# Scheduled filler matmuls on the tensor engine, added to the timetable as a new kind of row

A Trainium2 kernel in raw Bass, reviewed for correctness before it was run.

## The reference

~~~python
import numpy as np
import jax
import jax.numpy as jnp
def _softmax(x, axis=-1):
    return jax.nn.softmax(x, axis=axis)
def _gelu(x):
    return jax.nn.gelu(x, approximate=True)
def _silu(x):
    return jax.nn.silu(x)
def _sigmoid(x):
    return jax.nn.sigmoid(x)
def _layernorm(x, axis=-1, eps=1e-05):
    m = jnp.mean(x, axis=axis, keepdims=True)
    v = jnp.var(x, axis=axis, keepdims=True)
    return (x - m) / jnp.sqrt(v + eps)
def _scatter_add(tgt, idx, src, axis=0):
    return tgt.at[idx].add(src)
def _segment_sum(src, seg, n):
    return jax.ops.segment_sum(src, seg, n)
kernel_name = 'mk_hybrid_d1_jaxref_r8_52dbc0'
def setup_inputs(seed: int=0):
    np.random.seed(seed)
    _w = jnp.asarray
    def _L0_attn_a_setup():
        import jax, jax.numpy as jnp
        import numpy as np
        DIM = 128
        N_HEADS = 16
        HEAD_DIM = DIM // N_HEADS
        WINDOW = 32
        STRIDE = 64
        PATTERN = 'combined'
        def _sparse_mask(T):
            rows = jnp.arange(T)[:, None]
            cols = jnp.arange(T)[None, :]
            causal = cols <= rows
            sliding = causal & (cols >= rows - WINDOW + 1)
            strided = causal & ((rows - cols) % STRIDE == 0)
            if PATTERN == 'sliding':
                return sliding
            if PATTERN == 'strided':
                return strided
            return sliding | strided
        key = jax.random.key(seed)
        kx, kq, kk, kv, ko = jax.random.split(key, 5)
        s = 1.0 / np.sqrt(DIM)
        return {'x': jax.random.normal(kx, (1, 512, DIM), dtype=jnp.float32), 'Wq': jax.random.normal(kq, (DIM, DIM), dtype=jnp.float32) * s, 'Wk': jax.random.normal(kk, (DIM, DIM), dtype=jnp.float32) * s, 'Wv': jax.random.normal(kv, (DIM, DIM), dtype=jnp.float32) * s, 'Wo': jax.random.normal(ko, (DIM, DIM), dtype=jnp.float32) * s}
    _L0_attn_a_in = _L0_attn_a_setup()
    def _L0_attn_b_setup():
        import jax, jax.numpy as jnp
        from jax import lax
        import numpy as np
        D_MODEL = 128
        D_STATE = 16
        D_CONV = 4
        EXPAND = 2
        D_INNER = EXPAND * D_MODEL
        DT_RANK = -(-D_MODEL // 16)
        BATCH, SEQLEN = (2, 128)
        def _mamba_block(x, ln_g, ln_b, W_in, conv_w, conv_b, W_xp, W_dt, b_dt, A_log, D_param, W_out, res_scale):
            B, L, D = x.shape
            E, N, K, R = (D_INNER, D_STATE, D_CONV, DT_RANK)
            mu = jnp.mean(x, axis=-1, keepdims=True)
            var = jnp.mean(jnp.square(x - mu), axis=-1, keepdims=True)
            xn = (x - mu) * lax.rsqrt(var + 1e-05) * ln_g + ln_b
            xz = jnp.einsum('bld,de->ble', xn, W_in)
            u, z = jnp.split(xz, 2, axis=-1)
            uc = u.transpose(0, 2, 1)
            conv = lax.conv_general_dilated(uc, conv_w[:, None, :], window_strides=(1,), padding=[(K - 1, 0)], feature_group_count=E, dimension_numbers=('NCH', 'OIH', 'NCH'))
            u2 = jax.nn.silu(conv + conv_b[None, :, None]).transpose(0, 2, 1)
            x_dbl = jnp.einsum('ble,er->blr', u2, W_xp)
            dt_lo, Bm, Cm = (x_dbl[..., :R], x_dbl[..., R:R + N], x_dbl[..., R + N:])
            dt = jax.nn.softplus(jnp.einsum('blr,re->ble', dt_lo, W_dt) + b_dt)
            A = -jnp.exp(A_log)
            def step(h, inp):
                dt_t, B_t, C_t, u_t = inp
                dA = jnp.exp(dt_t[..., None] * A)
                h = dA * h + (dt_t * u_t)[..., None] * B_t[:, None, :]
                y_t = jnp.einsum('ben,bn->be', h, C_t)
                return (h, y_t)
            h0 = jnp.zeros((B, E, N), x.dtype)
            xs = (dt.transpose(1, 0, 2), Bm.transpose(1, 0, 2), Cm.transpose(1, 0, 2), u2.transpose(1, 0, 2))
            _, ys = lax.scan(step, h0, xs)
            y = ys.transpose(1, 0, 2) + u2 * D_param
            y = y * jax.nn.silu(z)
            out = jnp.einsum('ble,ed->bld', y, W_out)
            return x + res_scale * out
        key = jax.random.key(seed)
        ks = jax.random.split(key, 12)
        s_in = 1.0 / np.sqrt(D_MODEL)
        s_e = 1.0 / np.sqrt(D_INNER)
        s_r = 1.0 / np.sqrt(DT_RANK)
        x = jax.random.normal(ks[0], (BATCH, SEQLEN, D_MODEL), jnp.float32)
        ln_g = jnp.ones((D_MODEL,), jnp.float32)
        ln_b = jnp.zeros((D_MODEL,), jnp.float32)
        W_in = jax.random.normal(ks[1], (D_MODEL, 2 * D_INNER), jnp.float32) * s_in
        conv_w = jax.random.normal(ks[2], (D_INNER, D_CONV), jnp.float32) * (1.0 / np.sqrt(D_CONV))
        conv_b = jnp.zeros((D_INNER,), jnp.float32)
        W_xp = jax.random.normal(ks[3], (D_INNER, DT_RANK + 2 * D_STATE), jnp.float32) * s_e
        W_dt = jax.random.normal(ks[4], (DT_RANK, D_INNER), jnp.float32) * s_r
        dt = jnp.exp(jax.random.uniform(ks[5], (D_INNER,)) * (np.log(0.1) - np.log(0.001)) + np.log(0.001))
        b_dt = dt + jnp.log(-jnp.expm1(-dt))
        A_log = jnp.log(jnp.broadcast_to(jnp.arange(1, D_STATE + 1, dtype=jnp.float32), (D_INNER, D_STATE)))
        D_param = jnp.ones((D_INNER,), jnp.float32)
        W_out = jax.random.normal(ks[6], (D_INNER, D_MODEL), jnp.float32) * s_e
        res_scale = jnp.ones((1,), jnp.float32)
        return dict(x=x, ln_g=ln_g, ln_b=ln_b, W_in=W_in, conv_w=conv_w, conv_b=conv_b, W_xp=W_xp, W_dt=W_dt, b_dt=b_dt, A_log=A_log, D_param=D_param, W_out=W_out, res_scale=res_scale)
    _L0_attn_b_in = _L0_attn_b_setup()
    def _L0_ffn_setup():
        import jax, jax.numpy as jnp
        import numpy as np
        import math
        D_IN = 128
        FEATURES = (512, 512, 128)
        BATCH, SEQ = (8, 256)
        def _conn_dense(kernel_bool, x):
            w = jnp.where(kernel_bool, jnp.float32(1.0), jnp.float32(-1.0))
            return x @ w
        key = jax.random.key(seed)
        kx, kk0, kk1, kk2 = jax.random.split(key, 4)
        x = jax.random.normal(kx, (BATCH, SEQ, D_IN), dtype=jnp.float32)
        k0 = jax.random.randint(kk0, (2 * D_IN, FEATURES[0]), 0, 2).astype(jnp.bool_)
        k1 = jax.random.randint(kk1, (FEATURES[0], FEATURES[1]), 0, 2).astype(jnp.bool_)
        k2 = jax.random.randint(kk2, (FEATURES[1], FEATURES[2]), 0, 2).astype(jnp.bool_)
        s0 = jnp.asarray(1.0 / math.sqrt(2 * D_IN), dtype=jnp.float32)
        s1 = jnp.asarray(1.0 / math.sqrt(FEATURES[0]), dtype=jnp.float32)
        s2 = jnp.asarray(1.0 / math.sqrt(FEATURES[1]), dtype=jnp.float32)
        return {'x': x, 'k0': k0, 'k1': k1, 'k2': k2, 's0': s0, 's1': s1, 's2': s2}
    _L0_ffn_in = _L0_ffn_setup()
    _d = {'L0_attn_a_x': _L0_attn_a_in['x'], 'L0_attn_a_Wq': _L0_attn_a_in['Wq'], 'L0_attn_a_Wk': _L0_attn_a_in['Wk'], 'L0_attn_a_Wv': _L0_attn_a_in['Wv'], 'L0_attn_a_Wo': _L0_attn_a_in['Wo'], 'L0_attn_b_ln_g': _L0_attn_b_in['ln_g'], 'L0_attn_b_ln_b': _L0_attn_b_in['ln_b'], 'L0_attn_b_W_in': _L0_attn_b_in['W_in'], 'L0_attn_b_conv_w': _L0_attn_b_in['conv_w'], 'L0_attn_b_conv_b': _L0_attn_b_in['conv_b'], 'L0_attn_b_W_xp': _L0_attn_b_in['W_xp'], 'L0_attn_b_W_dt': _L0_attn_b_in['W_dt'], 'L0_attn_b_b_dt': _L0_attn_b_in['b_dt'], 'L0_attn_b_A_log': _L0_attn_b_in['A_log'], 'L0_attn_b_D_param': _L0_attn_b_in['D_param'], 'L0_attn_b_W_out': _L0_attn_b_in['W_out'], 'L0_attn_b_res_scale': _L0_attn_b_in['res_scale'], 'L0_ffn_k0': _L0_ffn_in['k0'], 'L0_ffn_k1': _L0_ffn_in['k1'], 'L0_ffn_k2': _L0_ffn_in['k2'], 'L0_ffn_s0': _L0_ffn_in['s0'], 'L0_ffn_s1': _L0_ffn_in['s1'], 'L0_ffn_s2': _L0_ffn_in['s2']}
    _x0 = _d['L0_attn_a_x']
    _d['L0_attn_a_x'] = jax.random.normal(jax.random.fold_in(jax.random.key(seed), 1), (4, 1024, 128), dtype=_x0.dtype)
    del _x0
    return _d
def reference(L0_attn_a_x, L0_attn_a_Wq, L0_attn_a_Wk, L0_attn_a_Wv, L0_attn_a_Wo, L0_attn_b_ln_g, L0_attn_b_ln_b, L0_attn_b_W_in, L0_attn_b_conv_w, L0_attn_b_conv_b, L0_attn_b_W_xp, L0_attn_b_W_dt, L0_attn_b_b_dt, L0_attn_b_A_log, L0_attn_b_D_param, L0_attn_b_W_out, L0_attn_b_res_scale, L0_ffn_k0, L0_ffn_k1, L0_ffn_k2, L0_ffn_s0, L0_ffn_s1, L0_ffn_s2):
    def _L0_attn_a_ref(x, Wq, Wk, Wv, Wo):
        import jax, jax.numpy as jnp
        import numpy as np
        DIM = 128
        N_HEADS = 16
        HEAD_DIM = DIM // N_HEADS
        WINDOW = 32
        STRIDE = 64
        PATTERN = 'combined'
        def _sparse_mask(T):
            rows = jnp.arange(T)[:, None]
            cols = jnp.arange(T)[None, :]
            causal = cols <= rows
            sliding = causal & (cols >= rows - WINDOW + 1)
            strided = causal & ((rows - cols) % STRIDE == 0)
            if PATTERN == 'sliding':
                return sliding
            if PATTERN == 'strided':
                return strided
            return sliding | strided
        B, T, C = x.shape
        scale = HEAD_DIM ** (-0.5)
        def split_heads(t):
            return t.reshape(B, T, N_HEADS, HEAD_DIM).transpose(0, 2, 1, 3)
        Q = split_heads(jnp.einsum('btc,dc->btd', x, Wq))
        K = split_heads(jnp.einsum('btc,dc->btd', x, Wk))
        V = split_heads(jnp.einsum('btc,dc->btd', x, Wv))
        scores = jnp.einsum('bhqd,bhkd->bhqk', Q, K) * scale
        mask = _sparse_mask(T)
        scores = jnp.where(mask[None, None], scores, -jnp.inf)
        attn = jax.nn.softmax(scores, axis=-1)
        attn = jnp.nan_to_num(attn, nan=0.0)
        out = jnp.einsum('bhqk,bhkd->bhqd', attn, V)
        out = out.transpose(0, 2, 1, 3).reshape(B, T, C)
        return jnp.einsum('btc,dc->btd', out, Wo)
    def _L0_attn_b_ref(x, ln_g, ln_b, W_in, conv_w, conv_b, W_xp, W_dt, b_dt, A_log, D_param, W_out, res_scale):
        import jax, jax.numpy as jnp
        from jax import lax
        import numpy as np
        D_MODEL = 128
        D_STATE = 16
        D_CONV = 4
        EXPAND = 2
        D_INNER = EXPAND * D_MODEL
        DT_RANK = -(-D_MODEL // 16)
        BATCH, SEQLEN = (2, 128)
        def _mamba_block(x, ln_g, ln_b, W_in, conv_w, conv_b, W_xp, W_dt, b_dt, A_log, D_param, W_out, res_scale):
            B, L, D = x.shape
            E, N, K, R = (D_INNER, D_STATE, D_CONV, DT_RANK)
            mu = jnp.mean(x, axis=-1, keepdims=True)
            var = jnp.mean(jnp.square(x - mu), axis=-1, keepdims=True)
            xn = (x - mu) * lax.rsqrt(var + 1e-05) * ln_g + ln_b
            xz = jnp.einsum('bld,de->ble', xn, W_in)
            u, z = jnp.split(xz, 2, axis=-1)
            uc = u.transpose(0, 2, 1)
            conv = lax.conv_general_dilated(uc, conv_w[:, None, :], window_strides=(1,), padding=[(K - 1, 0)], feature_group_count=E, dimension_numbers=('NCH', 'OIH', 'NCH'))
            u2 = jax.nn.silu(conv + conv_b[None, :, None]).transpose(0, 2, 1)
            x_dbl = jnp.einsum('ble,er->blr', u2, W_xp)
            dt_lo, Bm, Cm = (x_dbl[..., :R], x_dbl[..., R:R + N], x_dbl[..., R + N:])
            dt = jax.nn.softplus(jnp.einsum('blr,re->ble', dt_lo, W_dt) + b_dt)
            A = -jnp.exp(A_log)
            def step(h, inp):
                dt_t, B_t, C_t, u_t = inp
                dA = jnp.exp(dt_t[..., None] * A)
                h = dA * h + (dt_t * u_t)[..., None] * B_t[:, None, :]
                y_t = jnp.einsum('ben,bn->be', h, C_t)
                return (h, y_t)
            h0 = jnp.zeros((B, E, N), x.dtype)
            xs = (dt.transpose(1, 0, 2), Bm.transpose(1, 0, 2), Cm.transpose(1, 0, 2), u2.transpose(1, 0, 2))
            _, ys = lax.scan(step, h0, xs)
            y = ys.transpose(1, 0, 2) + u2 * D_param
            y = y * jax.nn.silu(z)
            out = jnp.einsum('ble,ed->bld', y, W_out)
            return x + res_scale * out
        return _mamba_block(x, ln_g, ln_b, W_in, conv_w, conv_b, W_xp, W_dt, b_dt, A_log, D_param, W_out, res_scale)
    def _L0_ffn_ref(x, k0, k1, k2, s0, s1, s2):
        import jax, jax.numpy as jnp
        import numpy as np
        import math
        D_IN = 128
        FEATURES = (512, 512, 128)
        BATCH, SEQ = (8, 256)
        def _conn_dense(kernel_bool, x):
            w = jnp.where(kernel_bool, jnp.float32(1.0), jnp.float32(-1.0))
            return x @ w
        h = jnp.concatenate([x, -x], axis=-1)
        h = s0 * _conn_dense(k0, h)
        h = jax.nn.relu(h) * 2
        h = s1 * _conn_dense(k1, h)
        h = jax.nn.relu(h) * 2
        h = s2 * _conn_dense(k2, h)
        return h
    x = L0_attn_a_x
    x = x + _L0_attn_a_ref(_layernorm(x, axis=-1), L0_attn_a_Wq, L0_attn_a_Wk, L0_attn_a_Wv, L0_attn_a_Wo)
    x = x + _L0_ffn_ref(_layernorm(x, axis=-1), L0_ffn_k0, L0_ffn_k1, L0_ffn_k2, L0_ffn_s0, L0_ffn_s1, L0_ffn_s2)
    x = x + _L0_attn_b_ref(_layernorm(x, axis=-1), L0_attn_b_ln_g, L0_attn_b_ln_b, L0_attn_b_W_in, L0_attn_b_conv_w, L0_attn_b_conv_b, L0_attn_b_W_xp, L0_attn_b_W_dt, L0_attn_b_b_dt, L0_attn_b_A_log, L0_attn_b_D_param, L0_attn_b_W_out, L0_attn_b_res_scale)
    x = x + _L0_ffn_ref(_layernorm(x, axis=-1), L0_ffn_k0, L0_ffn_k1, L0_ffn_k2, L0_ffn_s0, L0_ffn_s1, L0_ffn_s2)
    return x
_drawn_inputs = setup_inputs
def setup_inputs(seed=0):
    import zlib
    import numpy as np
    out = dict(_drawn_inputs(seed))
    spreads = {'L0_attn_b_ln_g': (1.0, 0.574),
     'L0_attn_b_ln_b': (0.0, 0.587),
     'L0_attn_b_conv_b': (0.0, 0.8),
     'L0_attn_b_D_param': (1.0, 0.6)}
    factors = {'L0_attn_b_W_dt': 3.376, 'L0_attn_b_b_dt': 3.887, 'L0_attn_b_A_log': 3.241}
    for name, (base, spread) in spreads.items():
        noise = np.random.default_rng([zlib.crc32(name.encode()), seed]).standard_normal(out[name].shape)
        drawn = base * np.exp(spread * noise) if base else spread * noise
        out[name] = jnp.asarray(drawn.astype(out[name].dtype))
    for name, factor in factors.items():
        out[name] = (out[name] * factor).astype(out[name].dtype)
    return out
~~~

## The kernel before

This version passed the check below.

Parts that the change does not touch are left out, as marked.

~~~python
from contextlib import ExitStack
import numpy as np
import concourse.bass as bass
from concourse import mybir
F32 = mybir.dt.float32
BF16 = mybir.dt.bfloat16
F16 = mybir.dt.float16
U8 = mybir.dt.uint8
ALU = mybir.AluOpType
ACT = mybir.ActivationFunctionType
AX = mybir.AxisListType
NB, T, C, NH, HD = 4, 1024, 128, 16, 8
E2, NS, KC, RK = 2, 16, 4, 8
EPS = 1e-5
NEG = -1e30
TABLES = "natural_log_exp_and_others"
CONST, NCONST = {}, 0
for _name, _n in (("ident", 128), ("qmask", 4), ("csel", 56), ("one8", 1)):
    CONST[_name] = (NCONST, _n)
    NCONST += _n
W2 = {"al": (0, 32), "wx": (32, 82), "wo": (114, 128), "vec": (242, 10)}
NW2 = 252
def constants():
    out = np.zeros((128, NCONST), np.float32)
    def put(name, a):
        at, n = CONST[name]
        out[: a.shape[0], at:at + n] = a.reshape(a.shape[0], n)
    p = np.arange(128)
    put("ident", np.eye(128, dtype=np.float32))
    put("qmask", ((p[:, None] // 8 % 4 == np.arange(4)[None, :]) * float(HD) ** -0.5).astype(np.float32))
    put("csel", (np.arange(56)[None, :] == 24 + p[:, None] % 8).astype(np.float32))
    put("one8", (p == RK).astype(np.float32))
    return out
def masks_rows():
# ... lines 35 to 40 left out
    return np.tile(np.concatenate([first, win, win, stride], 1), (4, 1)).astype(np.float32)
PAD = 64
GROUPS = [(1, g) for g in range(4)] + [(0, g) for g in range(4)]
UNITS = [(kind, g, kk) for kind, g in GROUPS for kk in range(2 if kind else 4)]
NU = len(UNITS)
def group_of(u):
    return u // 2 if u < 8 else 4 + (u - 8) // 4
NM, NR = 2 * NB, 32
NCORE = NM * NR
def channels(r):
    return r // 16, r % 4, r % 16 // 4
DRIVEN_P = [0, 1, 5, 9, 13, 17, 21, 25, 29]
# ... lines 53 to 56 left out
FFN_ORDER = [(0, 1, 0), (0, 1, 1), (1, 1, 0), (1, 1, 1), (0, 2, 0), (0, 2, 1), (2, 1, 0), (2, 1, 1), (1, 2, 1), (3, 1, 0), (1, 2, 0), (3, 1, 1), (2, 2, 0), (2, 2, 1), (3, 2, 0), (3, 2, 1)]
FFN_AT = {f: i for i, f in enumerate(FFN_ORDER)}
BATCHES = [(b,) for b in range(NB)]
HALVES = [(m,) for m in range(NM)]
BATCH_HALVES = [(b, h) for b in range(NB) for h in range(2)]
BLOCKS = [(m, eb) for m in range(NM) for eb in range(2)]
GROUPS_OF = [(b, g) for b in range(NB) for g in range(8)]
UNITS_OF = [(b, u) for b in range(NB) for u in range(NU)]
FAR_OF = [(b, u) for b in range(NB) for u in range(8)]
JOINS = [(b, g) for b in range(NB) for g in range(4)]
PASSES = [(f,) for f in FFN_ORDER]
LAYERS = [(f, mo) for f in FFN_ORDER for mo in range(4)]
CORE = [(u,) for u in range(NCORE)]
PAIRS = CORE[::2]
FOURS = [(k,) for k in range(NCORE // 4)]
STEPS = [
# ... lines 73 to 75 left out
    (BATCHES, 'aap_p akp_p store_d'),
    (BATCH_HALVES, 'aln_p aln_s aln_t ano_s aqk_s aqk_t'),
    (GROUPS_OF, 'afar_v aval_s aval_t'),
    (UNITS_OF, 'aown_s apv_t asc_s asc_t asc_v atr_s atr_t'),
    (PASSES, 'fl3_t fl3_v fln_p fln_s fln_t fln_v flo_v fno_s'),
    (LAYERS, 'fl1_s fl1_t fl1_v fl2_s fl2_t'),
# ... lines 82 to 93 left out
PLACES = {
# ... lines 95 to 101 left out
    "aln_s": [1029, 1125, 6970, 7027, 23212, 23392, 42850, 43831],
    "aln_t": [952, 1038, 6888, 6945, 23105, 23307, 42766, 43750],
    "aln_v": [2223, 5336, 5583, 5693, 30850, 39196],
    "an_s": [1082],
    "ano_s": [773, 942, 3368, 5759, 15174, 16091, 33838, 40340],
    "aown_s": [2320, 2595, 2885, 3132, 3455, 4025, 4268, 4510, 4753, 4996, 5239, 5482, 5844, 6067, 6312, 6620, 7079, 7846, 7880, 9573, 9870,
# ... lines 108 to 111 left out
        62930, 63388, 64912],
    "apv_t": [2243, 2486, 2810, 3055, 3322, 3948, 4191, 4433, 4676, 4919, 5162, 5405, 5747, 5990, 6235, 6543, 7002, 7430, 7804, 9496, 9793,
        9981, 11843, 12156, 12907, 13150, 13473, 14327, 16139, 16437, 16625, 17219, 17653, 18092, 18722, 19350, 19880, 20807, 21059,
        21462, 21653, 22099, 22656, 22998, 23364, 23670, 24032, 24598, 29382, 29835, 30859, 31435, 32183, 32576, 33269, 33878, 35270,
# ... lines 116 to 118 left out
    "aqk_s": [1306, 1401, 10250, 10594, 24057, 24584, 43259, 44806],
    "aqk_t": [1092, 1282, 10034, 10283, 23843, 24295, 42980, 44589],
    "aqm_s": [10977, 11154, 12183, 13204, 14139, 16461, 18132, 20809, 25365, 25662, 27721, 30077, 31288, 32601, 35642, 37500, 45272, 45580,
        46428, 48569, 49667, 51356, 55772, 57665],
    "aqm_v": [1579, 1702, 2111, 2700, 3805, 4386, 5088, 6151],
    "asc_s": [1988, 2184, 2538, 2800, 2996, 3692, 3817, 4171, 4375, 4647, 4898, 5103, 5348, 5595, 5952, 6174, 6530, 6727, 7097, 7896, 7953,
# ... lines 125 to 128 left out
        60991, 62873, 63169],
    "asc_t": [1702, 1817, 2132, 2402, 2712, 3002, 3500, 3836, 4079, 4322, 4565, 4808, 5051, 5293, 5611, 5879, 6121, 6405, 6750, 7172, 7562,
        8935, 9657, 9846, 11571, 11707, 12772, 13119, 13625, 13840, 15579, 16319, 16489, 17083, 17517, 17956, 18586, 19214, 19553, 20648,
        20933, 21294, 21514, 21960, 22520, 22862, 23171, 23534, 26945, 27211, 28936, 29649, 30723, 31112, 31860, 32447, 33687, 34569,
# ... lines 133 to 141 left out
    "atr_s": [2132, 2374, 2745, 2944, 3187, 3875, 4079, 4322, 4565, 4808, 5051, 5293, 5536, 5879, 6121, 6367, 6675, 7154, 7738, 8225, 9627,
# ... lines 143 to 146 left out
        62030, 63114, 63336],
    "atr_t": [2055, 2296, 2606, 2867, 3108, 3760, 4000, 4243, 4486, 4729, 4972, 5215, 5457, 5800, 6043, 6288, 6598, 7055, 7483, 8119, 9548,
        9603, 10474, 10529, 12616, 12960, 13203, 13761, 14391, 16192, 16246, 16971, 17271, 17706, 18144, 18774, 19402, 20572, 20854,
        21217, 21407, 21705, 22164, 22708, 23051, 23417, 23722, 24085, 28783, 29072, 30614, 30671, 31558, 32235, 32290, 33585, 34892,
# ... lines 151 to 153 left out
    "aval_s": [1626, 1750, 2623, 3247, 3481, 3588, 5652, 6785, 7395, 7615, 13462, 14528, 16911, 17903, 20073, 22913, 27224, 27433, 31884, 32809,
        34156, 35535, 37756, 39346, 45975, 46096, 49959, 51744, 52342, 52589, 58292, 59270],
    "aval_t": [1471, 1528, 2563, 3162, 3222, 3374, 5512, 6650, 7310, 7370, 13257, 14443, 16776, 17760, 19933, 22763, 27093, 27150, 31799, 32629,
        33931, 35377, 37562, 39084, 45890, 45951, 49619, 51626, 52218, 52466, 58168, 59146],
    "bp_s": [13149, 23020, 30890, 41533, 50663, 58562, 67219, 74903],
# ... lines 159 to 261 left out
    "jout_t": [6342, 7114, 12096, 13362, 20495, 23777, 24139, 26693, 37853, 39623, 42706, 43807, 58799, 59918, 63054, 65519],
    "jrec_v": [5940, 6732, 9710, 12882, 19956, 21926, 23522, 25416, 37184, 39110, 41115, 43176, 56971, 59278, 61275, 65023],
    "jsub_p": [5025, 6267, 7616, 10573, 18296, 21339, 22433, 24724, 35813, 37700, 40286, 41910, 54961, 58291, 60949, 63962],
    "jsum_p": [5711, 6647, 9599, 12795, 19869, 21839, 23204, 25054, 36945, 38887, 41028, 43089, 56850, 59161, 61084, 64938],
    "jtr_v": [6274, 7066, 10551, 13311, 20447, 23278, 23892, 26163, 37711, 39544, 41663, 43736, 57554, 59831, 61610, 65469],
    "jx_v": [6518, 7196, 12181, 13508, 20577, 23929, 24224, 26817, 37962, 39768, 42823, 43896, 58959, 60079, 63202, 65626],
    "mln_p": [9723, 16431, 27086, 35013, 46026, 52359, 62772, 69780],
    "mln_s": [10495, 17130, 27557, 36833, 46605, 52881, 63229, 70237],
    "mln_t": [10226, 17026, 27464, 36726, 46394, 52799, 63150, 70158],
    "mln_v": [9603, 16306, 26915, 34615, 45902, 52234, 62612, 69502],
    "mno_s": [9969, 16678, 27348, 35319, 46285, 52694, 63029, 70037],
    "mout_t": [26052, 33322, 45156, 53184, 60334, 69394, 76527, 82152],
    "mout_v": [26320, 33573, 45402, 53505, 60578, 69632, 76813, 82388],
    "mu_s": [11331, 11595, 18635, 19266, 28317, 28751, 38326, 38765, 47340, 47735, 54051, 54357, 63988, 64324, 70922, 71307],
    "mu_t": [10796, 11186, 18198, 18829, 27858, 28341, 37914, 38355, 46930, 47315, 53560, 53947, 63527, 63915, 70510, 70898],
    "mx_d": [12193, 19999, 29446, 39660, 48462, 55159, 64922, 71905],
    "mx_s": [12121, 19924, 29371, 39584, 48387, 55084, 64850, 71833],
    "mx_t": [11907, 19689, 29126, 39322, 48146, 54864, 64636, 71619],
    "mz_s": [10872, 17542, 27898, 37254, 46936, 53208, 63552, 70577],
    "mz_t": [10604, 17326, 27666, 37015, 46714, 53025, 63336, 70319],
    "one_v": [1689],
    "out_p": [14981, 15241, 15521, 16163, 16963, 17374, 18039, 18598, 19013, 19389, 20696, 21081, 21581, 21919, 23284, 23849, 24491, 24824,
        25262, 25619, 26267, 26497, 26728, 27755, 28113, 28601, 28958, 29316, 30314, 30682, 31858, 32089, 32500, 32760, 33316, 33831,
        34628, 35555, 35912, 36238, 36687, 37799, 38244, 38629, 38967, 40770, 41108, 42010, 42268, 42628, 42858, 44148, 45052, 45295,
        45663, 46686, 47050, 47360, 47669, 48148, 49449, 49807, 50167, 51093, 51323, 51711, 51969, 53145, 53530, 54045, 54430, 54687,
        55393, 56034, 56418, 56931, 57478, 58518, 58903, 59241, 59916, 60591, 61603, 61851, 62209, 62542, 63441, 63732, 64189, 64677,
        65689, 66174, 66531, 67019, 67887, 68118, 68348, 68609, 69137, 69522, 70449, 70707, 71114, 71372, 71629, 72528, 72913, 73297,
        74488, 74745, 75257, 75515, 75773, 76006, 76515, 76825, 77450, 77808, 78079, 78620, 78851, 79436, 79667, 80005, 80504, 81068,
        81299, 81586],
    "scan_v": [14324, 14601, 14957, 15074, 15264, 15391, 15582, 15896, 16086, 16418, 16963, 17150, 17659, 17909, 18252, 18443, 18630, 18883,
        19074, 19262, 19642, 19981, 20098, 20614, 20930, 21208, 21325, 21651, 22074, 22327, 22581, 22907, 23159, 23547, 24090, 24386,
        24579, 24696, 25058, 25441, 25560, 25680, 26043, 26200, 26389, 26508, 26628, 27027, 27507, 27799, 27919, 28111, 28302, 28484,
        28677, 28938, 29593, 30133, 30252, 30551, 30670, 31208, 31610, 31729, 31849, 32165, 32282, 32560, 32928, 33042, 33303, 33642,
        34384, 34499, 34939, 35127, 35438, 35555, 35991, 36108, 36441, 36558, 37209, 37399, 37998, 38115, 38305, 38493, 38681, 38796,
        39651, 40017, 40414, 40531, 41140, 41533, 41894, 42013, 42206, 42397, 42587, 42704, 42934, 43201, 44416, 44781, 44901, 45163,
        45282, 45531, 45651, 46014, 46539, 46918, 47037, 47230, 47421, 47537, 47730, 48011, 48620, 49126, 49309, 49429, 49783, 50035,
        50228, 50644, 50760, 51002, 51119, 51309, 51669, 51785, 51976, 52381, 52950, 53200, 53390, 53771, 53959, 54073, 54264, 54452,
        55086, 55264, 55748, 55865, 56168, 56285, 56402, 56718, 56996, 57113, 57440, 57923, 58175, 58289, 58528, 58645, 58840, 59159,
        59377, 60462, 60917, 61301, 61493, 61722, 61912, 62029, 62222, 62412, 63085, 63239, 63481, 63600, 63793, 63910, 64103, 64392,
        64650, 65048, 65230, 65350, 65507, 65786, 66316, 66509, 66699, 66816, 67009, 67224, 67720, 68137, 68254, 68371, 68714, 69008,
        69125, 69242, 69701, 69818, 70009, 70196, 70384, 70499, 70689, 70877, 71065, 71179, 71370, 71993, 72209, 72325, 72650, 73079,
        73267, 73689, 73803, 74035, 74294, 74470, 74708, 74898, 75143, 75264, 75515, 75711, 76206, 76383, 76503, 76696, 77079, 77199,
        77390, 77580, 77830, 77947, 78187, 78380, 78570, 78687, 78927, 79185, 79375, 79492, 79685, 79875, 80136, 80373, 80565, 80756,
        80946, 81075, 81266, 81456],
    "set_v": [2990, 3917],
    "silu_s": [11669, 19340, 28868, 38844, 47884, 54474, 64398, 71381],
    "store_d": [43704, 67672, 80244, 84685],
    "vz_p": [400],
    "yev_v": [19577, 24321, 28419, 32496, 36922, 43772, 47946, 52534, 55500, 59766, 64511, 68504, 71929, 76067, 79046, 81944],
}
def timetable():
    rows = []
    for whom, names in STEPS:
        for name in names.split():
            rows += [(at, name, args) for at, args in zip(PLACES[name], whom, strict=True)]
    return [(name, args) for _, name, args in sorted(rows, key=lambda r: r[0])]
def hybrid_block(nc, ins, out):
    ctx = ExitStack()
    with ctx:
        def sb(name, shape, dt=F32):
            return ctx.enter_context(nc.sbuf_tensor(name, shape, dt))
        def sem(name):
            return ctx.enter_context(nc.semaphore(name))
        banks = [ctx.enter_context(nc.psum_tensor(f"ps{i}", [128, 512], F32)) for i in range(8)]
        dtd = [nc.dram_tensor(f"dtd{i}", (256, 512), F32, kind="Internal").ap() for i in range(2)]
        dud = [nc.dram_tensor(f"dud{i}", (256, 512), F32, kind="Internal").ap() for i in range(2)]
        bcd = [nc.dram_tensor(f"bcd{i}", (32, 512), F32, kind="Internal").ap() for i in range(2)]
        cst = sb("cst", [128, NCONST + 384])
        wgt = sb("wgt", [128, NW2])
        def const(name, rows=128):
            at, n = CONST[name]
            return cst[0:rows, at:at + n]
        ident, qmask, csel, one8 = (const(n) for n in ("ident", "qmask", "csel", "one8"))
        masks = sb("masks", [128, 224], BF16)
        e4 = sb("e4", [128, 128], BF16)
        X = sb("X", [128, NB * 8, C])
        WT = cst[:, NCONST:NCONST + 384].rearrange("p (i n) -> p i n", i=3)
        w3 = sb("w3", [128, 512])
        Win = w3[:, 0:256]
        Wout = w3[:, 256:512].rearrange("p (a n) -> p a n", a=2)
        Wk = sb("Wk", [128, KC, 256])
        Al, Wx, WO, vec = (wgt[:, at:at + n] for at, n in (W2[n] for n in ("al", "wx", "wo", "vec")))
        Wx = Wx.rearrange("p (a n) -> p a n", a=2)
        Wdt = sb("Wdt", [9, 256])
        An = sb("An", [128, 32])
        cvb, Dp = vec[:, 0:2], vec[:, 2:4]
        lng, lnb, res = vec[:, 4:5], vec[:, 5:6], vec[:, 6:7]
        s3 = vec[:, 7:10]
        sgn = sb("sgn", [128, 8])
        fsc = sb("fsc", [128, 4])
        FS = fsc[:, 3:4]
        expo = sb("expo", [128, 8])
        w0 = sb("w0", [128, 512], F16)
        w1 = sb("w1", [128, 4, 512], F16)
        w2 = sb("w2", [128, 4, 128])
        ND = 12
        D = sb("d", [128, ND, 512])
        mraw0 = D[:, 0, 0:224]
        mraw1 = D[:, 2:4, :].rearrange("p a n -> p (a n)")
        cwr = D[:, 4:6, :].rearrange("p a n -> p (a n)")
        kraw = D[:, 6:8, :].rearrange("p a n -> p (a n)").bitcast(U8)[:, 0:3584]
        k0r = kraw[:, 0:1024].rearrange("p (a n) -> p a n", a=2)
# ... lines 364 to 366 left out
        LN = {n: (sb(f"{n}st", [128, k, 6]), sb(f"{n}mv", [128, k, 2]), sb(f"{n}rs", [128, 2, k])) for n, k in (("a", 8), ("f", 4), ("m", 4))}
        mr = sb("mr", [128, 7, 4])
        LNA = sb("lna", [128, 8, C])
        aP = LNA[:, :, :].rearrange("p a n -> p (a n)")
        LNF = sb("lnf", [128, 4, C])
        LNM = sb("lnm", [128, 4, C])
        aT = sb("aT", [128, 32 + T])
        KD = sb("KD", [128, 4, PAD + T])
        QT = sb("QT", [128, T])
        QM = [sb(f"qm{i}", [128, 8, 4, 32]) for i in range(2)]
# ... lines 377 to 379 left out
        PT = [sb(f"pt{i}", [128, 4, 128]) for i in range(2)]
        ZF = [sb(f"zf{i}", [128, 4, 4, 16]) for i in range(3)]
        ZN = [sb(f"zn{i}", [128, 8, 4, 9]) for i in range(2)]
        MN = [sb(f"mn{i}", [128, 8, 4]) for i in range(2)]
        FC = sb("fc", [128, 2, T])
        FR = [sb(f"fr{i}", [128, 2, 8, 2, 16]) for i in range(2)]
        JW = [sb(f"jw{i}", [128, 4, 32]) for i in range(2)]
        JT = sb("jt", [128, 256])
# ... lines 388 to 396 left out
        NT = 6
        DT = sb("dt", [128, NT, 512])
        BR = [sb(f"br{i}", [128, 512]) for i in range(2)]
        CR = [sb(f"cr{i}", [128, 512]) for i in range(2)]
        hl = sb("hl", [128, NR])
        l_x = [sem(f"l_x{i}") for i in range(2 * NB)]
        l_w1, l_w2, l_w3, l_m0, l_wu, l_cw, l_k, l_wdt, l_out = (sem(n) for n in ("l_w1", "l_w2", "l_w3", "l_m0", "l_wu", "l_cw", "l_k", "l_wdt", "l_out"))
        l_bc, l_br, l_dt, l_du = (sem(n) for n in ("l_bc", "l_br", "l_dt", "l_du"))
        l_d = [sem(f"l_d{i}") for i in range(ND)]
# ... lines 406 to 420 left out
        V_SEL, V_FFN, V_WK, V_END = 7, 17, 20, 20
        emptied = {}
        class Ring:
            def __init__(self, which):
                self.which, self.n = which, 0
            def turn(self, eng, *by):
                k = self.which[self.n % len(self.which)]
                self.n += 1
                for s, v in emptied.get(k, ()):
                    eng.wait_ge(s, v)
                emptied[k] = by
                return banks[k]
        bank_of = {}
        NG = 2
        PB = banks[3]
        rings = {"work": Ring([4, 5, 6, 7, 0, 1, 2, 3])}
        PY = Ring([2])
# ... lines 438 to 440 left out
        def _(eng):
# ... lines 442 to 446 left out
            load_x(0, 0)
            load(cst[:, :], ins["w1"], l_w1)
            load_x(0, 1)
            load(mraw0, ins["masks"], l_m0)
# ... lines 451 to 474 left out
            def du_d(m, eb):
# ... lines 476 to 479 left out
                eng.dma_start(dud[m % 2][128 * eb:128 * eb + 128, :], sE[:, :]).then_inc(l_du, 16)
            def rows(src, u):
                m, r = u // NR, u % NR
                eb, q, w = channels(r)
                e = 128 * eb + 32 * q + 8 * w
                return src[m % 2][e:e + 8, :].unsqueeze(0).to_broadcast((16, 8, 512))
            def dt8_d(u):
                if u >= NT:
                    eng.wait_ge(s_da, u - NT + 1)
                eng.wait_ge(l_dt, 16 * (u // 16 + 1))
                eng.dma_start(DT[:, u % NT, :], rows(dtd, u)).then_inc(l_t[u % NT], 16)
            def du8_d(u):
                if u == 0:
# ... lines 493 to 495 left out
                eng.wait_ge(l_du, 16 * (u // 16 + 1))
                eng.dma_start(D[:, u % ND, :], rows(dud, u)).then_inc(l_d[u % ND], 16)
            def store_d(b):
                eng.wait_ge(v_fx, max(FFN_AT[b, 2, h] for h in range(2)) + 1)
                eng.dma_start(out[b], X[:, 8 * b:8 * b + 8, :].rearrange("p a c -> p (a c)")).then_inc(l_out, 16)
            mine = {"mx_d": mx_d, "dt_d": dt_d, "du_d": du_d, "dt8_d": dt8_d, "du8_d": du8_d, "store_d": store_d}
            for name, at in plan:
                if name in mine:
                    mine[name](*at)
            eng.wait_ge(l_out, 16 * NB)
        @block.tensor
        def _(eng):
            def turn(*by):
                return rings["work"].turn(eng, *by)
            def aln_t(b, h):
                bank = bank_of["aln", b, h] = turn((s_aat, 2 * b + h + 1))
                if b == h == 0:
                    eng.wait_ge(l_w1, 16)
                eng.wait_ge(s_ano, 2 * b + h + 1)
                if b or h:
                    eng.wait_ge(p_ano, 2 * b + h)
                for k in range(4):
                    t = eng.transpose(bank[:, 128 * k:128 * k + 128], LNA[:, 4 * h + k, :], ident)
                t.then_inc(t_atr, 1)
            def aqk_out(b, h, i):
                if b == 0:
                    return (v_akd if h != i else s_aqk), h + 1
                return s_aqk, 4 * b - 1 + 2 * h + i
            def aqk_t(b, h):
                eng.wait_ge(s_aat, 2 * b + h + 1)
                for i in ((0, 1) if b else (1, 0)):
                    bank = bank_of["aqk", b, h, i] = turn(aqk_out(b, h, i))
                    eng.matmul(bank[:, :], WT[:, i, :], aT[:, 32 + 512 * h:544 + 512 * h], start=True, stop=True).then_inc(t_aqk, 1)
            def aval_t(b, gi):
                kind, g = GROUPS[gi]
                bank = bank_of["av", b, gi] = turn((s_av, 8 * b + gi + 1))
                if kind:
                    eng.wait_ge(p_aap, 2 * b + 2)
                    for k in range(2):
                        m = 2 * g + k
                        t = eng.matmul(bank[:, 128 * k:128 * k + 128], aP[:, 128 * m:128 * m + 128], WT[:, 2, :], start=True, stop=True)
                else:
                    for k in range(4):
                        m = 4 * g + k
                        for s in range(2):
                            t = eng.matmul(bank[64 * s:64 * s + 64, 128 * k:128 * k + 128],
                                           aT[:, 64 * m + 32 * s:64 * m + 32 * s + 64], WT[:, 2, :], start=True, stop=True)
                t.then_inc(t_av, 1)
            def asc_t(b, u):
                kind, g, kk = UNITS[u]
                U, gi = NU * b + u, group_of(u)
# ... lines 547 to 554 left out
                else:
                    mk = masks[:, 64:192].unsqueeze(1).to_broadcast((128, 4, 128))
                eng.matmul(bank[:, :], e4[:, :], mk, start=True, stop=False, skip_group_check=True)
                bw = bank[:, :].rearrange("p (a w k) -> p a w k", a=4, w=nw)
                if b == 0:
# ... lines 560 to 569 left out
                for k in range(nw):
# ... lines 571 to 576 left out
                    else:
                        at = 64 * (m % 16) + m // 16
                        rk = KD[:, :, at:at + 127:2]
                    t = eng.matmul(dst, lq, rk, start=False, stop=(k == nw - 1), skip_group_check=True)
                t.then_inc(t_sc, 1)
            def atr_t(b, u):
                U = NU * b + u
# ... lines 584 to 586 left out
                for k in range(4):
                    t = eng.transpose(bank[:, 128 * k:128 * k + 128], sx[:, 128 * k:128 * k + 128], ident)
                t.then_inc(t_at, 1)
            def apv_t(b, u):
                kind, g, kk = UNITS[u]
                U, gi = NU * b + u, group_of(u)
# ... lines 593 to 598 left out
                for a in range(4):
                    for j in range(4):
                        t = eng.matmul(bo[32 * j:32 * j + 32, :, a, :], pt[:, a, 32 * j:32 * j + 32], V[:, kk, :, 4 * a + j, :], start=True, stop=True)
                t.then_inc(t_pv, 1)
            def jout_t(b, g):
                J = 4 * b + g
# ... lines 605 to 608 left out
                for k in range(2):
                    t = eng.matmul(bank[:, 128 * k:128 * k + 128], JT[:, 128 * k:128 * k + 128], WO, start=True, stop=True)
                t.then_inc(t_jo, 1)
            def fln_t(f):
# ... lines 613 to 616 left out
                for k in range(4):
                    t = eng.transpose(bank[:, 128 * k:128 * k + 128], LNF[:, k, :], ident)
                t.then_inc(t_ftr, 1)
            def fl1_t(f, mo):
# ... lines 621 to 648 left out
            def mln_t(m):
# ... lines 650 to 652 left out
                for k in range(4):
                    t = eng.transpose(bank[:, 128 * k:128 * k + 128], LNM[:, k, :], ident)
                t.then_inc(t_mtr, 1)
            def mz_t(m):
# ... lines 657 to 659 left out
                for eb in range(2):
                    n = 2 * m + eb
                    bank = bank_of["mz", m, eb] = turn((s_mz, n + 1))
                    eng.matmul(bank[:, :], Win[:, 128 * eb:128 + 128 * eb], xnT[:, 4:516], start=True, stop=True).then_inc(t_mz, 1)
            def mu_t(m, eb):
                n = 2 * m + eb
                if n == 0:
                    eng.wait_ge(v_set, V_WK)
                if eb == 0:
                    eng.wait_ge(s_mxn, 2 * m + 2)
                bank = bank_of["mu", m, eb] = turn((s_mu, n + 1))
                for k in range(KC):
                    t = eng.matmul(bank[:, :], Wk[:, k, 128 * eb:128 * eb + 128], xnT[:, 1 + k:513 + k],
                                   start=(k == 0), stop=(k == KC - 1))
                t.then_inc(t_mu, 1)
            def mx_t(m):
                if m == 0:
                    eng.wait_ge(l_w2, 16)
                bank = bank_of["mx", m] = turn((s_mx, m + 1))
                eng.wait_ge(s_silu, m + 1)
                for eb in range(2):
                    t = eng.matmul(bank[0:41, :], Wx[:, eb, :], u2[m % 2][:, eb, :], start=(eb == 0), stop=(eb == 1))
                t.then_inc(t_mx, 1)
            def dt_t(m, eb):
                n = 2 * m + eb
                if n == 0:
                    eng.wait_ge(l_wdt, 16)
                    rings["work"] = Ring([4, 5, 6, 7])
                bank = bank_of["md", m, eb] = turn((v_md, 2 * n + 2))
                eng.wait_ge(s_mx, m + 1)
                eng.matmul(bank[:, :], Wdt[0:9, 128 * eb:128 * eb + 128], xS[0:9, :], start=True, stop=True).then_inc(t_md, 1)
            def csum_t(k):
                m, eb, w = k // 8, k // 4 % 2, k % 4
                if w == 0:
                    bank_of["y", m, eb] = PY.turn(eng, (v_yg, 2 * m + eb + 1))
                bank = bank_of["y", m, eb]
                eng.wait_ge(p_cm, 4 * k + 4)
                for q in range(4):
                    t = eng.matmul(bank[32 * q:32 * q + 32, :], csel[:, 24 - 8 * w:56 - 8 * w], D[:, (4 * k + q) % ND, :],
                                   start=(w == 0), stop=(w == 3))
                t.then_inc(t_y, 1)
            def mout_t(m):
                yg = u2[m % 2]
                if m == 0:
                    eng.wait_ge(l_w3, 16)
                bank = bank_of["mo", m] = turn((v_mo, m + 1))
                eng.wait_ge(p_gt, 2 * m + 2)
                for k in range(4):
                    for eb in range(2):
                        t = eng.matmul(bank[:, 128 * k:128 * k + 128], yg[:, eb, 128 * k:128 * k + 128], Wout[:, eb, :],
                                       start=(eb == 0), stop=(eb == 1))
                t.then_inc(t_mo, 1)
            mine = {"aln_t": aln_t, "aqk_t": aqk_t, "aval_t": aval_t, "asc_t": asc_t, "atr_t": atr_t, "apv_t": apv_t,
                    "jout_t": jout_t, "fln_t": fln_t, "fl1_t": fl1_t, "fl2_t": fl2_t, "fl3_t": fl3_t,
                    "mln_t": mln_t, "mz_t": mz_t, "mu_t": mu_t, "mx_t": mx_t, "dt_t": dt_t, "csum_t": csum_t,
                    "mout_t": mout_t}
            for name, at in plan:
                if name in mine:
                    mine[name](*at)
        @block.vector
        def _(eng):
            def stats(name, src, n, at, st_sem, ag_sem, done):
                st, mv, _ = LN[name]
                for j in range(n):
                    eng.bn_stats(st[:, at + j, :], src(j)).then_inc(st_sem, 1)
                for j in range(n):
                    eng.wait_ge(st_sem, done + j + 1)
                    eng.bn_aggr(mv[:, at + j, :], st[:, at + j, :]).then_inc(ag_sem, 1)
            def aln_v(b, h):
                eng.wait_ge(l_x[2 * b + h], 16)
                if b:
                    eng.wait_ge(p_ars, 8 * b + 4 * h - 4)
                    eng.wait_ge(v_aag, 8 * b + 4 * h - 4)
                stats("a", lambda j: X[:, 8 * b + 4 * h + j, :], 4, 4 * h, v_ast, v_aag, 8 * b + 4 * h)
            for h in range(2):
                aln_v(0, h)
            eng.memset(aT[:, 0:32], 0.0).then_inc(v_clr, 1)
            eng.memset(none[:, :], 0.0).then_inc(v_clr, 1)
            eng.wait_ge(l_m0, 16)
            eng.tensor_copy(masks[:, :], mraw0).then_inc(v_set, 2)
            eng.wait_ge(l_w1, 16)
            for k in range(4):
                eng.tensor_copy(e4[:, 32 * k:32 * k + 32], ident[:, 0:32]).then_inc(v_set, 2 if k == 3 else 1)
            def ones(v, n):
                r = 128 // n
                for k in range(n):
                    eng.memset(v[r * k:r * k + r, :, k, :, 8], 1.0).then_inc(v_one, 1)
            for v in V2:
                eng.memset(v[:, :, :, :, :], 0.0).then_inc(v_clr, 1)
            for z in ZF:
                eng.memset(z[:, :, :, :], 0.0).then_inc(v_clr, 1)
            eng.wait_ge(v_clr, 7)
            for v in V2:
                ones(v, 4)
            def one_v():
                eng.wait_ge(p_vz, 2)
                for v in V1:
                    ones(v, 2)
            def set_v(i):
                if i == 0:
                    eng.wait_ge(l_w2, 16)
                    eng.tensor_scalar(sgn[:, 0:3], s3, 0.0, None, ALU.is_gt).then_inc(v_set, 1)
                    eng.tensor_scalar(sgn[:, 3:6], s3, 0.0, None, ALU.is_lt).then_inc(v_set, 1)
# ... lines 763 to 811 left out
            def asc_v(b, u):
                kind, g, kk = UNITS[u]
                U = NU * b + u
# ... lines 815 to 825 left out
                eng.wait_ge(t_sc, U + 1)
                eng.tensor_reduce(mm, sv, AX.X, ALU.max, negate=True).then_inc(v_mx, 1)
                eng.wait_ge(v_mx, U + 1)
                if U >= 2:
# ... lines 830 to 840 left out
            def aback_v(b, g):
                J = 4 * b + g
# ... lines 843 to 849 left out
            def jrec_v(b, g):
                J = 4 * b + g
                eng.wait_ge(p_jf, 3 * J + 3)
                eng.reciprocal(JW[g % 2][:, 2, :], JW[g % 2][:, 2, :]).then_inc(v_jr, 1)
            def jtr_v(b, g):
                J = 4 * b + g
# ... lines 856 to 859 left out
            def jx_v(b, g):
                J = 4 * b + g
# ... lines 862 to 918 left out
            def scan_v(u):
# ... lines 920 to 926 left out
                if m % 2:
                    eng.wait_ge(p_hl, NR * (m // 2) + r + 1)
                eng.tensor_tensor_scan(d, banks[u % NG][:, :], d, hl[:, r:r + 1] if m % 2 else 0.0, ALU.mult, ALU.add).then_inc(v_sc, 1)
            def yev_v(m, eb):
                if m == eb == 0:
# ... lines 932 to 936 left out
            def mout_v(m):
# ... lines 938 to 941 left out
                eng.scalar_tensor_tensor(xv, bank_of["mo", m][:, :], res, xv, ALU.mult, ALU.add).then_inc(v_mo, 1)
            mine = {"set_v": set_v, "one_v": one_v, "akd_v": akd_v, "aqm_v": aqm_v, "aln_v": aln_v, "asc_v": asc_v, "afar_v": afar_v, "aback_v": aback_v, "jrec_v": jrec_v, "jtr_v": jtr_v, "jx_v": jx_v,
                    "fln_v": fln_v, "flo_v": flo_v, "fl1_v": fl1_v, "fl3_v": fl3_v, "mln_v": mln_v, "dt_v": dt_v, "dr_v": dr_v,
                    "drive_v": drive_v, "scan_v": scan_v, "yev_v": yev_v, "mout_v": mout_v}
            for name, at in plan:
                if name in mine and not (name == "aln_v" and at[0] == 0):
                    mine[name](*at)
        @block.scalar
        def _(eng):
# ... lines 951 to 1026 left out
            def asc_s(b, u):
                U = NU * b + u
# ... lines 1029 to 1031 left out
            def atr_s(b, u):
                U = NU * b + u
# ... lines 1034 to 1037 left out
            def aown_s(b, u):
                kind, g, kk = UNITS[u]
                U = NU * b + u
# ... lines 1041 to 1052 left out
            def jexp_s(b, g):
                J = 4 * b + g
# ... lines 1055 to 1133 left out
            def bp_s(m):
                if m == 0:
                    for sm, v in emptied.get(3, ()):
                        eng.wait_ge(sm, v)
                else:
# ... lines 1139 to 1141 left out
            def decay_s(u):
# ... lines 1143 to 1146 left out
                if u < NG:
                    for sm, v in emptied.get(u, ()):
                        eng.wait_ge(sm, v)
                else:
                    eng.wait_ge(v_sc, u - NG + 1)
                eng.wait_ge(l_t[u % NT], 16 * (u // NT + 1))
                eng.activation(banks[u % NG][:, :], DT[:, u % NT, :], ACT.Exp, scale=An[:, g:g + 1]).then_inc(s_da, 1)
            mine = {"an_s": an_s, "ano_s": ano_s, "aln_s": aln_s, "aqk_s": aqk_s, "aqm_s": aqm_s, "aval_s": aval_s, "asc_s": asc_s, "atr_s": atr_s, "aown_s": aown_s, "jexp_s": jexp_s,
                    "fno_s": fno_s, "fln_s": fln_s, "fl1_s": fl1_s, "fl2_s": fl2_s, "mno_s": mno_s, "mln_s": mln_s, "mz_s": mz_s, "mu_s": mu_s, "silu_s": silu_s,
                    "mx_s": mx_s, "dt_s": dt_s, "bp_s": bp_s, "decay_s": decay_s}
            for name, at in plan:
                if name in mine:
                    mine[name](*at)
        @block.gpsimd
        def _(eng):
            eng.memset(expo[:, :], -0.5).then_inc(p_set, 1)
            eng.memset(KD[:, :, :], 0.0).then_inc(p_set, 1)
            eng.wait_ge(p_set, 1)
            def scales(name, at, rs_sem, done):
                _, mv, rs = LN[name]
                c = slice(at, at + 4)
                eng.tensor_scalar(rs[:, 0, c], mv[:, c, 1], 1.0, EPS, ALU.mult, ALU.add).then_inc(rs_sem, 1)
                eng.tensor_scalar(rs[:, 1, c], mv[:, c, 0], -1.0, 0.0, ALU.mult, ALU.add).then_inc(rs_sem, 1)
# ... lines 1170 to 1211 left out
            def jsub_p(b, g):
                J = 4 * b + g
# ... lines 1214 to 1222 left out
            def jsum_p(b, g):
                J = 4 * b + g
# ... lines 1225 to 1231 left out
            def jmix_p(b, g):
                J = 4 * b + g
# ... lines 1234 to 1317 left out
            def gate_p(m, eb):
# ... lines 1319 to 1321 left out
                eng.tensor_tensor(yg[:, eb, :], yg[:, eb, :], zs[m % 2][:, eb, :], ALU.mult).then_inc(p_gt, 1)
            mine = {"vz_p": vz_p, "aln_p": aln_p, "aap_p": aap_p, "akp_p": akp_p, "jsub_p": jsub_p, "jsum_p": jsum_p, "jmix_p": jmix_p, "fln_p": fln_p,
                    "mln_p": mln_p, "dt_p": dt_p, "du_p": du_p, "drive_p": drive_p, "out_p": out_p, "gate_p": gate_p}
            for name, at in plan:
                if name in mine:
                    mine[name](*at)
_INS = {"conv_w": "L0_attn_b_conv_w"}
def layouts(inputs):
# ... lines 1330 to 1351 left out
def kernel(**inputs):
# ... lines 1353 to 1358 left out
    for short, name in _INS.items():
        a = _np.ascontiguousarray(inputs[name])
        arrays[f"in_{short}"] = a
        args[short] = nc.dram_tensor(f"in_{short}", a.shape, _mybir.dt.from_np(a.dtype), kind="ExternalInput").ap()
    for name, a in {"masks": masks_rows(), **layouts(inputs)}.items():
        arrays[f"in_{name}"] = a
        args[name] = nc.dram_tensor(f"in_{name}", a.shape, _mybir.dt.from_np(a.dtype), kind="ExternalInput").ap()
    o = nc.dram_tensor("out_0", (NB, 128, 8 * C), _mybir.dt.float32, kind="ExternalOutput").ap()
# ... lines 1367 to 1370 left out
~~~

## The change

The tensor engine idles while it waits for other engines, and its clock drops after a long enough gap. The change adds a table, `WARM`, of places in the plan where a short run of identity-by-identity products is issued just before a real tensor step. Each run writes 128 columns of a PSUM bank whose last tenant has been read out, and nobody reads the products. Real work, its order and its semaphores stay as they were.

~~~diff
--- before.py
+++ after.py
@@ -308,10 +308,19 @@
     "store_d": [43704, 67672, 80244, 84685],
     "vz_p": [400],
     "yev_v": [19577, 24321, 28419, 32496, 36922, 43772, 47946, 52534, 55500, 59766, 64511, 68504, 71929, 76067, 79046, 81944],
 }
+WARM = [
+    (952, 2, 8), (1038, 2, 5), (2055, 2, 3), (3760, 4, 5), (7804, 4, 2), (7928, 4, 2), (12616, 5, 11), (12772, 7, 3), (13473, 7,
+    1), (14270, 2, 12), (14790, 2, 2), (20495, 4, 9), (20807, 4, 1), (21217, 4, 3), (22520, 4, 7), (23534, 4, 1), (25009, 7, 13),
+    (27464, 7, 3), (27666, 7, 5), (29382, 5, 1), (30145, 6, 6), (31558, 6, 2), (40367, 6, 8), (41847, 7, 5), (49322, 6, 15),
+    (50953, 6, 10), (56119, 6, 5), (58114, 6, 12), (64636, 6, 6), (64922, 7, 3), (65416, 4, 10), (65519, 5, 1), (65735, 6, 5),
+    (67733, 6, 5), (69787, 7, 6), (70158, 7, 10), (70319, 4, 3), (71619, 4, 8), (72385, 4, 14), (72599, 4, 5), (74483, 6, 5),
+    (75010, 5, 16), (75155, 5, 1), (77016, 5, 2), (77769, 5, 6), (78045, 4, 6), (78858, 4, 27), (79674, 4, 27), (80075, 4, 11),
+    (81206, 5, 3), (81823, 5, 3), (82152, 5, 8), (82854, 5, 18), (83068, 5, 5), (84155, 5, 2),
+]
 def timetable():
-    rows = []
+    rows = [(at, "warm_t", (k, products)) for at, k, products in WARM]
     for whom, names in STEPS:
         for name in names.split():
             rows += [(at, name, args) for at, args in zip(PLACES[name], whom, strict=True)]
     return [(name, args) for _, name, args in sorted(rows, key=lambda r: r[0])]
@@ -708,9 +717,15 @@
                     for eb in range(2):
                         t = eng.matmul(bank[:, 128 * k:128 * k + 128], yg[:, eb, 128 * k:128 * k + 128], Wout[:, eb, :],
                                        start=(eb == 0), stop=(eb == 1))
                 t.then_inc(t_mo, 1)
-            mine = {"aln_t": aln_t, "aqk_t": aqk_t, "aval_t": aval_t, "asc_t": asc_t, "atr_t": atr_t, "apv_t": apv_t,
+            def warm_t(k, products):
+                for s, v in emptied.get(k, ()):
+                    eng.wait_ge(s, v)
+                eng.wait_ge(l_w1, 16)
+                for _ in range(products):
+                    eng.matmul(banks[k][:, 0:128], ident, ident, start=True, stop=True)
+            mine = {"warm_t": warm_t, "aln_t": aln_t, "aqk_t": aqk_t, "aval_t": aval_t, "asc_t": asc_t, "atr_t": atr_t, "apv_t": apv_t,
                     "jout_t": jout_t, "fln_t": fln_t, "fl1_t": fl1_t, "fl2_t": fl2_t, "fl3_t": fl3_t,
                     "mln_t": mln_t, "mz_t": mz_t, "mu_t": mu_t, "mx_t": mx_t, "dt_t": dt_t, "csum_t": csum_t,
                     "mout_t": mout_t}
             for name, at in plan:
~~~

## The check

The check is the build for the chip, then a run in the instruction-level simulator with its race detector on. The run must end, and the outputs must be finite and agree with the reference within bounds. The ways it can end:

A. it passes
B. a data race: two accesses to the same memory (SBUF, PSUM or DRAM) that nothing orders, a PSUM bank conflict among them
C. a semaphore race: a wait that different increments can meet, or an increment or clear that is not ordered with a wait and can change what the wait sees
D. deadlock or hang: instructions wait on each other for ever, whether the build finds the cycle, the simulator stops, or the run times out
E. NaN or inf turns up in an output or on the way
F. wrong values: finite, but they differ from the reference by more than the check allows
G. a read of memory that was never written or still holds another tile's data, or an access out of bounds
H. the build refuses the kernel: no space, an operand or instruction that the hardware rules do not allow, or a check of the builder such as low-precision accumulation
I. the chip stops the program with an error

## The review, before the run

**Which banks are touched.** The `k` column of `WARM` holds only 2, 4, 5, 6 and 7. ScalarE's `decay_s` writes banks 0 and 1, and `PB = banks[3]` is bank 3. The first writes there are guarded by the final `emptied` entries, so a late filler there could have been an unordered write. None goes there, and `warm_t` never changes `emptied`, so the waits built later in `decay_s` and `bp_s` are unchanged.

**Filler against the previous tenant's reader.** `warm_t` issues `for s, v in emptied.get(k, ()): eng.wait_ge(s, v)`, exactly what `Ring.turn` does before it hands out the same bank. The entry is set in the same call that issues the tenant's matmuls, so it always names the latest tenant. Readers are finished before the filler writes, so there is no PSUM bank conflict.

**Filler against the next tenant.** The filler increments nothing, and the next `turn` waits only on the old entry. Filler and tenant are both matmuls on one engine, and the Trainium skill (TensorE page) says they start and complete in program order. The kernel already relies on this. Four transposes share one `t.then_inc`, and `mu_t` accumulates four products with no wait between them.

**Bank 2.** Fillers sit at 952, 1038, 2055, 14270 and 14790.
- At 952 and 1038 there is no tenant yet.
- At 2055 the ring count is aln 4, 5; aqk 6, 7, 0, 1; aval 2, 3; asc 4, 5. Bank 2 holds `aval_t(0,0)` (1471), read by `aval_s` at 1626.
- At 14270 and 14790 scanning is starting, so the work ring should already be `[4, 5, 6, 7]`.
- The first `csum_t` needs `p_cm` at 4. If the fourth `out_p` (16163) supplies it, both fillers precede the accumulation group kept open across `csum_t` calls. No later filler uses bank 2.

**Deadlock.** A filler could wait for a reader that needs a later tensor step. Rows sort stably and `WARM` comes first, so a filler whose time equals a tensor row's runs directly before it. Where the ring can be counted, some fillers use the very bank that row takes next, others do not:
- At 20807 `apv_t` takes 7, the next rows take 4, 5 and 6, and `atr_t` at 21217 takes 7 again, not the listed 4.
- At 22520 the row takes 6, and counting reaches 6 again at 23534, not the listed 4.
- From 70158 on 7, `mz_t` at 70319 takes 4 and 5, `mu_t` takes 6 and 7, and `mx_t` at 71619 takes 4, as listed.

In the last case the filler's bank wait is one the next step makes anyway.

Other early fillers wait for the reader of an earlier tenant:
- At 3760, bank 4 holds `aval_t(0,3)` (3162), drained by `aval_s` at 3247.
- At 7804, bank 4 appears to hold score unit 19 (`asc_t` 7172). `asc_v` starts draining it without needing its exponential, and its buffer guard looks two units back.
- At 27666, even if bank 7 still holds `mln_t(2)`, `mln_s` at 27557 reads it and `mz_t` needs that result.

**Accumulation bits.** Filler products use `start=True, stop=True`. Visible tenants open with their own `start=True`, or use transposes, so no stale 1.0 is added in. The visible work-ring groups begin and end within one call, and no filler can fall inside a call.

**Operands.** `ident` is a 128×128 fp32 slice of `cst`, loaded under `l_w1`. `eng.wait_ge(l_w1, 16)` covers the filler at 952 and matches a single load. The output is 128 fp32 columns, within one bank. Only `ident` is read, so nothing unwritten is used.

**Semaphores and plan.** There are no new increments or clears, and every wait value already existed. Other engines filter by name, so `warm_t` rows reach only the tensor block. The tuples unpack as `(k, products)`.

**Numerics.** No result depends on the filler.

**Least trust.** The fillers whose bank is not the next in the ring, chiefly 7804 and 14270, since some drain times are in unshown lines. The unshown `fl1_t` to `fl3_t` bodies are the other gap, should one hold a bank across calls.

Chances: A 92, B 2, C 1, D 3, E 0, F 1, G 0, H 1, I 0.

Forecast: A.

## The result

The version passed the check. It also gave the right result on a Trainium2 chip.

## Which parts matter

Each of these was run through the same check:

- the change without its part at lines 312 to 313 (from `def timetable():`) of the kernel before: passed the check
- the change without its part at lines 712 to 712 (from `mine = {"aln_t": aln_t, "aqk_t": aqk_t, "aval_t": aval_t, "asc_t": asc`) of the kernel before: passed the check

## Why

The version passed, and it also gave the right result on a Trainium2 chip.

**Filler against a bank's last reader.** `warm_t` opens with `for s, v in emptied.get(k, ()):` and `eng.wait_ge(s, v)`. These are the waits that `Ring.turn` issues before it hands out the same bank. `turn` sets `emptied[k] = by` as the tensor code for the tenant is built, and `warm_t` is built in the same plan order, so the entry names the latest tenant. Without these lines a filler could have written a bank that ScalarE or VectorE was still reading.

**Filler against the next tenant.** No semaphore orders these two. Both are matmuls on TensorE, which complete in program order, so the tenant's write lands second.

**Banks outside the ring.** The table holds only banks 2, 4, 5, 6 and 7. ScalarE's `decay_s` writes banks 0 and 1 outside `turn`, and `PB` is bank 3. Had a late row named bank 0, its `emptied` entry would already have been met. The product could then have overwritten decay factors that `scan_v` had still to read.

**Bank 2 and deadlock.** In tensor order the first `csum_t` calls `PY.turn`, which sets bank 2's entry to `(v_yg, 1)`. The last product of the group, at `w == 3`, comes three `csum_t` calls later. A bank 2 filler between them would be the waiter, and the `csum_t` calls behind it would be what it needs. That would be a cycle if `v_yg` rises only after the whole group.

The last bank 2 filler is at 14790. `csum_t` waits for `eng.wait_ge(p_cm, 4 * k + 4)`, so k = 0 needs 4 and k = 63 needs 256. If `out_p`, whose body is left out, is what raises `p_cm`, its 128 rows supply those 256, an average of two each. At two per row, the value 4 comes with the row at 15241, after the filler. The places of `csum_t` are left out too, so it is inferred, not read, that its first row follows the filler.

**Work ring and deadlock.** `WARM` rows come first in `rows` and the sort is stable, so at equal times the filler precedes the tensor row. For example, `(70158, 7, 10)` stands before `mln_t` at 70158. If that step takes bank 7 and no row left out above takes a bank in between, `mz_t` takes 4 and 5, the two `mu_t` take 6 and 7, and `mx_t` at 71619 takes 4. The filler rows `(70319, 4, 3)` and `(71619, 4, 8)` match. Apart from `l_w1`, which the first `aln_t` also waits for, such a filler waits for what the next step waits for anyway.

**Accumulation.** The products use `start=True, stop=True`. The Trainium skill's PSUM page says such a first product clears the written-bits of the whole bank in the quadrants it touches. Between `start=True` and a later `start=False` of one open group, a filler in that bank would lose the partial sum. Each row is a whole call, so no filler falls inside a group that opens and closes in one call.

**Operands.** `ident` lies in `cst`, which arrives under `l_w1`. `eng.wait_ge(l_w1, 16)` covers the first filler, at 952.

**What the runs settle.** Both part-runs leave the fillers out of the program. Without the timetable part no row reaches the plan. Without the `mine` entry, `if name in mine` skips the rows. Their passes show that each half is inert alone, and they test none of the guards. The full run shows that in the simulator all fillers together neither hang nor race nor take the result outside the check's bounds.

**What stays open.** Whether each single wait is needed was not run. The bodies of `fl1_t` to `fl3_t` and several drain steps are left out above, so the run alone speaks for them. No timing is shown, so any gain in speed is unsettled.

## On a chip

The chip's right result speaks against a filler and a reader meeting in one bank at once for that run, and the ordering itself rests on the `emptied` waits in the code. Whether the fillers keep the array's clock up is not shown: the Trainium skill's TensorE page says the activity window is free-running, so the phase differs between runs.

## The review in hindsight

The forecast of A was right. Two steps decided it: the finding that `warm_t` issues "exactly what `Ring.turn` does before it hands out the same bank", and the check that the `k` column avoids banks 0, 1 and 3. The deadlock section then asked the right further question, whether a filler could wait for a reader that needs a later tensor step, and counted the ring for several rows.

One count looks off. The review says "If the fourth `out_p` (16163) supplies it". `out_p` has 128 rows, while `csum_t` at k = 63 needs `p_cm` at 256, so a row supplies two on average if `out_p`, whose body is left out, alone raises it. At that rate the value 4 arrives with the second row, at 15241. The margin to the filler at 14790 is then 451 units of the timetable instead of 1373. The conclusion stands.

The review listed the neighbouring bank 2 filler at 14270 among the least trusted, which was fair. It names the open group across `csum_t` calls but does not spell out the likely outcome of a misplaced filler there, a wait on `v_yg` that later tensor steps would have to satisfy.

## What to carry to other kernels

When filler matmuls are put into a schedule, check that each waits for the bank's last reader just as a real tenant would, and that no other engine writes that bank by a separate route. Then ask, for each filler, whether its wait can depend on a tensor step queued behind it; groups left open across calls are where to look first. A filler that starts a group clears the written-bits of its whole bank in the quadrants it writes, so it must not fall inside an open accumulation there. A part-run that makes the new code inert says nothing about the guards inside it.
